# A change to a kernel

A Trainium2 kernel in Tile. Each change is traced through the code before it is run; then its result is given, and at the end why.

## The inputs

From the reference program:

~~~python
kernel_name = 'mk_adj_resnorm_d2_adj_128_db3c4a'
def setup_inputs(seed: int = 0):
    np.random.seed(seed)
    _w = jnp.asarray
    def _rec_inputs():
        import jax
        import jax.numpy as jnp
        _gk = jax.random.key(seed)
        x = -0.003407 + 1.001 * jax.random.normal(jax.random.fold_in(_gk, 1), (2708, 128), jnp.float32)
        _a = jax.random.bernoulli(jax.random.fold_in(_gk, 2), 0.0014771, (2708, 2708))
        _a = jnp.logical_or(_a, jnp.swapaxes(_a, -1, -2))
        _a = jnp.logical_or(_a, jnp.eye(2708, dtype=bool))
        _af = _a.astype(jnp.float32)
        _af = _af * jax.random.uniform(jax.random.fold_in(_gk, 3), (2708, 2708), jnp.float32, 0.05, 5.06092)
        adj = _af
        return x, adj
    x, adj = _rec_inputs()
    def _L0_gnn_setup():
        import jax, jax.numpy as jnp
        import numpy as np
        N = 1024
        D = 128
        H = 8
        key = jax.random.key(seed)
        ks = jax.random.split(key, 7)
        s = (D * H) ** (-0.5)
        return {'x': jax.random.normal(ks[0], (N, D), dtype=jnp.float32), 'spatial_encoding': jax.random.normal(ks[1], (N, N), dtype=jnp.float32), 'edge_encoding': jax.random.normal(ks[2], (N, N), dtype=jnp.float32), 'Wq': jax.random.normal(ks[3], (D * H, D), dtype=jnp.float32) * s, 'Wk': jax.random.normal(ks[4], (D * H, D), dtype=jnp.float32) * s, 'Wv': jax.random.normal(ks[5], (D * H, D), dtype=jnp.float32) * s, 'Wo': jax.random.normal(ks[6], (D, D * H), dtype=jnp.float32) * s}
    _L0_gnn_all = _L0_gnn_setup()
    _L0_gnn_in = {k: v for k, v in _L0_gnn_all.items() if k in ('Wq', 'Wk', 'Wv', 'Wo', )}
    del _L0_gnn_all
    def _L1_gnn_setup():
        import jax, jax.numpy as jnp
        import numpy as np
        N = 16384
        DIM_IN = 128
        DIM_OUT = 128
        HIDDEN = (DIM_IN + DIM_OUT) // 2
        def gcn(x, adj, W, b):
            return adj @ (x @ W) + b
        key = jax.random.key(seed)
        ks = jax.random.split(key, 8)
        s_in = 1.0 / np.sqrt(DIM_IN)
        s_h = 1.0 / np.sqrt(HIDDEN)
        return {'x': jax.random.normal(ks[0], (N, DIM_IN), dtype=jnp.float32), 'adj': jax.random.uniform(ks[1], (N, N), dtype=jnp.float32) * (1.0 / N), 'W2': jax.random.uniform(ks[2], (DIM_IN, HIDDEN), minval=-s_in, maxval=s_in, dtype=jnp.float32), 'b2': jnp.zeros((HIDDEN,), dtype=jnp.float32), 'W4': jax.random.uniform(ks[3], (HIDDEN, DIM_OUT), minval=-s_h, maxval=s_h, dtype=jnp.float32), 'b4': jnp.zeros((DIM_OUT,), dtype=jnp.float32), 'res_w': jax.random.uniform(ks[4], (DIM_OUT, HIDDEN), minval=-s_h, maxval=s_h, dtype=jnp.float32), 'res_b': jax.random.uniform(ks[5], (DIM_OUT,), minval=-s_h, maxval=s_h, dtype=jnp.float32)}
    _L1_gnn_all = _L1_gnn_setup()
    _L1_gnn_in = {k: v for k, v in _L1_gnn_all.items() if k in ('W2', 'b2', 'W4', 'b4', 'res_w', 'res_b', )}
    del _L1_gnn_all
    return {
        "x": x,
        "adj": adj,
        "L0_gnn_Wq": _L0_gnn_in["Wq"],
        "L0_gnn_Wk": _L0_gnn_in["Wk"],
        "L0_gnn_Wv": _L0_gnn_in["Wv"],
        "L0_gnn_Wo": _L0_gnn_in["Wo"],
        "L1_gnn_W2": _L1_gnn_in["W2"],
        "L1_gnn_b2": _L1_gnn_in["b2"],
        "L1_gnn_W4": _L1_gnn_in["W4"],
        "L1_gnn_b4": _L1_gnn_in["b4"],
        "L1_gnn_res_w": _L1_gnn_in["res_w"],
        "L1_gnn_res_b": _L1_gnn_in["res_b"],
    }
~~~

## The kernel

This version passes the check below. Parts that the changes do not touch are left out, as marked.

~~~python
from contextlib import ExitStack
import concourse.bass as bass
import concourse.tile as tile
from concourse import mybir
from concourse.bass import ds, ts
from concourse.masks import make_identity
from concourse._compat import with_exitstack
F32 = mybir.dt.float32
F32R = mybir.dt.float32r
I32 = mybir.dt.int32
AF = mybir.ActivationFunctionType
ALU = mybir.AluOpType
AX = mybir.AxisListType
PSUM = bass.MemoryType.PSUM
DRAM = bass.MemoryType.DRAM
P = 128
H = 8
GB = 4
NB = 512
QB = 452
VW = H + 1
SUM_LOW = 1e-6
SUM_HIGH = 1e30
NEAR_LOW = 1e-30
NEAR_HIGH = 1e18
EPS = 1e-5
def chunks(n, w):
    return [(i, min(w, n - i)) for i in range(0, n, w)]
def interleave(plan, blocks, short, amid=(), bufs=4, patience=0.1):
    SCORES, SAME_ROWS, AFTER_SHORT, SHOWN, PRODUCT, SHORT_PRODUCT, AGAIN, ADD, OVERLAP, COPY, MULTIPLY, HOP = (
        0.40, 0.2, 0.31, 0.15, 0.89, 0.96, 0.80, 1.04, 0.03, 0.56, 3.1, 0.12)
    EXP, EXP_ADDED, EXP_TILE = 0.07, 0.14, 0.37
    PROJECT, TAKE, SPLIT = 0.5, 0.36, 1.0
# ... lines 34 to 36 left out
    for i, (pieces, two, _) in enumerate(plan):
# ... lines 38 to 45 left out
    ready, summed, queue, sums, again = {}, {}, [], None, False
# ... lines 47 to 71 left out
        at, what = soon[0] if soon else min(starts)
# ... lines 73 to 82 left out
        again = False
# ... lines 84 to 110 left out
def ends_of(plan, short):
    last = {}
    for i, (pieces, two, _) in enumerate(plan):
        for m in [m for p in pieces for m, _ in p] + [two]:
            last[m] = i
    order = sorted(last, key=lambda m: (last[m], m != short, m))
    return order[0], order[-1]
@with_exitstack
def graph_attention_gcn(ctx: ExitStack, tc: tile.TileContext, x, xT, adj, adjT, adjP,
                        WqT, WkT, WvT, WoT, W2, b2, W4, b4, res_wT, res_b, out):
    nc = tc.nc
    N, D = x.shape
    R = N * D
    NG = D // GB
    MC = chunks(N, P)
    NM = len(MC)
    NBS = chunks(N, NB)
    QBS = chunks(N, QB)
    NU = NM - 1
    SHORT = MC[NU][1]
    assert SHORT <= 32
    TWO_EXP = (2, 3, 5, 8, 10, 12, 14, 17, 20)
    half_scale = 0.5 * D ** -0.5
    const = ctx.enter_context(tc.tile_pool(name="const", bufs=1))
    dram = ctx.enter_context(tc.tile_pool(name="dram", bufs=1, space=DRAM))
    ident = const.tile([P, P], F32, name="ident")
    make_identity(nc, ident)
    qs = dram.tile([4 * H, R], F32, name="qs")
    ks = dram.tile([2 * H, R], F32, name="ks")
    vs = dram.tile([R, H], F32, name="vs")
    os_ = dram.tile([H + 1, R], F32, name="os")
    near_exp = {(b, m): dram.tile([P, QB], F32, name=f"ne{b}_{m}") for b in range(len(QBS)) for m in TWO_EXP}
    ends = const.tile([P, 2, len(QBS) * len(TWO_EXP)], F32, name="ends")
    wo = const.tile([P, H, D], F32, name="wo")
    w2, w4 = (const.tile([P, P], F32, name=f"w{i}") for i in range(2))
    near0 = const.tile([P, N], F32, name="near0")
    ot0 = const.tile([P, H + 1, P], F32, name="ot0")
    x0 = const.tile([P, D], F32, name="x0")
    b2_sb, b4_sb, rb_sb, bias = (const.tile([P, 1], F32, name=f"b{i}") for i in range(4))
# ... lines 150 to 155 left out
    with ExitStack() as s:
        kept = s.enter_context(tc.tile_pool(name="kept", bufs=1))
        raw = s.enter_context(tc.tile_pool(name="raw", bufs=1))
        kpool = s.enter_context(tc.tile_pool(name="kpool", bufs=2))
        qpool = s.enter_context(tc.tile_pool(name="qpool", bufs=2))
        cols = s.enter_context(tc.tile_pool(name="cols", bufs=9))
        twos = s.enter_context(tc.tile_pool(name="twos", bufs=3))
        ecols = s.enter_context(tc.tile_pool(name="ecols", bufs=7))
        k_short = [kept.tile([P, P], F32R, name=f"k_short{i}") for i in range(2)]
        v_short = [kept.tile([P, P], F32, name=f"v_short{i}") for i in range(2)]
        vals = [kept.tile([P, NU, GB * VW], F32, name=f"vals{i}") for i in range(2)]
        v_first = [kept.tile([P, P], F32, name=f"v_first{i}") for i in range(2)]
# ... lines 168 to 178 left out
        for m in range(NU):
            if m not in TWO_EXP:
                pairs += [[(m, 0), (m, 1)], [(m, 2), (m, 3)]]
            elif left_over.index(m) % 2:
                m0 = left_over[left_over.index(m) - 1]
                pairs.append([(m0, 0 if m0 == NU else left_out[m0]), (m, left_out[m])])
        cuts = (0, 4, 6, 9, 12, 15, 19, 22, 26, len(pairs))
        plan = [(pairs[cuts[i] : cuts[i + 1]], m, [j for j in range(GB) if j != left_out[m]])
                for i, m in enumerate(TWO_EXP)]
        assert sum(len(pieces) for pieces, _, _ in plan) == 2 * (NU - len(TWO_EXP)) + 5
        assert max(len(pieces) for pieces, _, _ in plan) <= 4
        first_chunk, last_chunk = ends_of(plan, NU)
        assert NU not in (first_chunk, last_chunk)
        steps = [(g, b, i) for g in range(NG) for b in range(len(QBS)) for i in range(len(plan))]
        def chunks_of(tiles):
            (m, _), (m1, _) = tiles
            return m if m == m1 else (m, m1)
        loads = []
        for g in range(NG):
            for b in range(len(QBS)):
                for pieces, two, _ in plan:
                    for m in [chunks_of(p) for p in pieces] + [-1 - two]:
                        if (g, b, m) not in loads[-3:]:
                            loads.append((g, b, m))
        groups, raw_keys, values, queries, adj_cols, exp_cols, acc = {}, {}, {}, {}, {}, {}, {}
        def load_keys(g, h, queue=nc.sync):
            if h == 0:
                groups[g] = kpool.tile([P, NU, P], F32R, tag="k", name="k"), k_short[g % 2], vals[g % 2], v_short[g % 2]
                raw_keys[g] = raw.tile([P, N], F32R, tag="k_raw", name="k_raw")
            queue.dma_start(raw_keys[g][ds(2 * H * h, 2 * H), :].bitcast(F32), ks[:, ds((GB * g + h // 2) * N, N)])
        def order_keys(g, i, copy=nc.gpsimd.tensor_copy):
            t, (k, kz, _, _) = raw_keys[g], groups[g]
            if i < 8:
                n = P // 8
                copy(k[:, :, ts(i, n)], t[:, ts(i, n * NU)].rearrange("p (q c) -> p c q", c=NU))
            else:
                for j in range(GB):
                    r = ds(32 * j, 32)
                    copy(kz[r, ds(32 * j, SHORT)], t[r, ds(P * NU, SHORT)])
        def load_values(g, j):
            if j == 0:
                values[g] = raw.tile([P, GB, NU * H], F32, tag="v_raw", name="v_raw")
            vz = v_short[g % 2]
            r0 = (GB * g + j) * N
            nc.sync.dma_start(values[g][:, j, :], vs[ds(r0, P * NU), :].rearrange("(p c) e -> p (c e)", c=NU))
            nc.sync.dma_start(vz[ds(32 * j, SHORT), ds(32 * j, H)], vs[ds(r0 + P * NU, SHORT), :])
        def spread_values(g, j):
            to = vals[g % 2].rearrange("p c (j e) -> p j c e", e=VW)
            v = values[g][:, j, :].rearrange("p (c e) -> p c e", e=H)
            nc.gpsimd.tensor_copy(to[:, j, :, :H], v)
            nc.gpsimd.tensor_copy(v_first[g % 2][:, ds(32 * j, H)], v[:, first_chunk, :])
        def load_q(g, b, j, queue=nc.sync):
            n0, nw = QBS[b]
            if j == 0:
                queries[g, b] = qpool.tile([P, QB], F32R, tag="q", name="q")
            queue.dma_start(queries[g, b][ds(32 * j, 32), :nw].bitcast(F32), qs[:, ds((GB * g + j) * N + n0, nw)])
        chunk_rows = adjP.rearrange("(c p) n -> p c n", p=P)
        def load_adj(n, queue=nc.sync):
            g, b, m = loads[n]
            n0, nw = QBS[b]
            if isinstance(m, tuple):
                t = adj_cols[g, b, m] = twos.tile([P, 2, QB], F32, tag="two", name="two")
                x, x1 = ((i + 1) % NM for i in m)
                queue.dma_start(t[:, :, :nw], chunk_rows[:, ds(x, 2, step=x1 - x), ds(n0, nw)])
            elif m < 0 and g > 0:
                t = exp_cols[g, b, -1 - m] = ecols.tile([P, QB], F32, tag="ecol", name="ecol")
                queue.dma_start(t[:, :nw], near_exp[b, -1 - m][:, :nw])
            else:
                t = adj_cols[g, b, m] = cols.tile([P, QB], F32, tag="col", name="col")
                m = -1 - m if m < 0 else m
                queue.dma_start(t[:, :nw], chunk_rows[:, m + 1, ds(n0, nw)])
        ahead = 8
        epool = s.enter_context(tc.tile_pool(name="weights", bufs=5))
        ppool = s.enter_context(tc.tile_pool(name="products", bufs=4))
        opool = s.enter_context(tc.tile_pool(name="sums", bufs=2))
        proj = s.enter_context(tc.tile_pool(name="proj", bufs=1))
        ps = s.enter_context(tc.tile_pool(name="ps_s", bufs=2, space=PSUM))
        pq = s.enter_context(tc.tile_pool(name="ps_q", bufs=1, space=PSUM))
        pa = s.enter_context(tc.tile_pool(name="ps_a", bufs=1, space=PSUM))
        s.enter_context(tc.manual_schedule())
        projections = (WkT, ks), (WqT, qs), (WvT, vs)
        FIRST = 2
        assert GB * N <= P * P
        quarters = [(c, i, h) for c in range(FIRST, NM) for i in range(3) for h in range(4)]
        QW = 2 * P
        given = {}
        def flat(t, n=1):
            t = t.rearrange("p a b -> p (a b)")
            return t if n == 1 else t.rearrange("p (n w) -> p n w", n=n)
        def load_quarter(n):
            c, i, h = quarters[n]
            i0, mi = MC[c]
            if i == h == 0:
                given[c] = proj.tile([P, P], F32, tag="xc", name="xc")
                nc.sync.dma_start(given[c][:, :mi], xT[:, ds(i0, mi)])
            given[c, i, h] = proj.tile([P, QW], F32, tag="wc", name="wc")
            nc.sync.dma_start(given[c, i, h], projections[i][0][:, ts(h, QW)])
        def project(n):
            c, i, h = quarters[n]
            i0, mi = MC[c]
            dst = projections[i][1]
            pp = ps.tile([P, 2, NB], F32, tag="s", name="s")
            nc.tensor.matmul(pp[:mi, 0, :QW], given[c][:, :mi], given.pop((c, i, h)), start=True, stop=True)
            a = proj.tile([P, QW], F32, tag="pa", name="pa")[:mi]
            nc.vector.tensor_scalar_mul(a, pp[:mi, 0, :QW], half_scale if i == 1 else 1.0)
            def load():
                if n + 1 < len(quarters):
                    load_quarter(n + 1)
            if i == 2:
                to = dst.rearrange("(i g) e -> i (g e)", g=P)[ds(i0, mi), ts(h, QW)]
                return [lambda: nc.sync.dma_start(to, a), load]
            o = proj.tile([P, 2, QW], F32R, tag="pr", name="pr")[:mi]
            def split():
                nc.gpsimd.tensor_copy(o[:, 0], a)
                nc.gpsimd.tensor_sub(o[:, 1], a, o[:, 0].bitcast(F32))
            def store(l, at):
                nc.sync.dma_start(dst.rearrange("r (i g) -> i r g", g=P)[ds(i0, mi), ds(H * at + 2 * h, 2)],
                                  o[:, l].bitcast(F32).rearrange("p (e g) -> p e g", g=P))
            def stores(l):
                for at in (2 * l, 2 * l + 1) if i == 1 else (l,):
                    store(l, at)
            return [split, load, lambda: stores(0), lambda: stores(1)]
        first_w = flat(epool.tile([P, 8, QB], F32, tag="e", name="e"))
        first_x = flat(ppool.tile([P, 3, QB], F32, tag="w", name="w"))
        nc.sync.dma_start(first_x[:, : FIRST * P], xT[:, : FIRST * P])
        for i in range(3):
            nc.scalar.dma_start(first_w[:, ds(2 * NB * i, 2 * NB)], projections[i][0])
        for n in range(3):
            load_adj(n, nc.scalar)
        warm = ps.tile([P, 2, NB], F32, tag="s", name="s")
        for _ in range(8):
            nc.tensor.matmul(warm[:, 0, :P], ident, ident, start=True, stop=True)
        def project_all(c, i, o):
            f = half_scale if i == 1 else 1.0
            for h in range(2):
                pp = ps.tile([P, 2, NB], F32, tag="s", name="s")[:, 0]
                nc.tensor.matmul(pp, first_x[:, ts(c, P)], first_w[:, ts(2 * i + h, NB)], start=True, stop=True)
                r = ts(h, NB)
                if i == 2:
                    nc.scalar.copy(o[:, r], pp)
                    continue
                hi, lo = (o[:, ds(2 * NB * l + NB * h, NB)] for l in range(2))
                nc.scalar.mul(hi.bitcast(F32R), pp, f)
                nc.vector.scalar_tensor_tensor(lo.bitcast(F32R), pp, f, hi, ALU.mult, ALU.subtract)
        def put(o, c, i, rows, part=0, queue=nc.sync):
            r0, n = rows
            dst, r = projections[i][1], ds(c * P + r0, n)
            if i == 2:
                queue.dma_start(dst.rearrange("(i g) e -> i (g e)", g=P)[r], o[ds(r0, n), : 2 * NB])
                return
            l = part // 2 if i == 1 else part
            queue.dma_start(dst.rearrange("r (i g) -> i r g", g=P)[r, ts(part, H)],
                            o[ds(r0, n), ts(l, 2 * NB)].rearrange("p (e g) -> p e g", g=P))
        n_near = -(-((GB * N - 1) // P + 1) // 16) * 16
        assert n_near < P
        near_rows, far_rows, whole = (0, n_near), (n_near, P - n_near), (0, P)
        k0, q0 = (flat(epool.tile([P, 8, QB], F32, tag="e", name="e")) for _ in range(2))
        v0 = flat(ppool.tile([P, 3, QB], F32, tag="w", name="w"))
        project_all(0, 0, k0)
        for l in range(2):
            put(k0, 0, 0, near_rows, l)
        project_all(0, 1, q0)
        for part in range(4):
            put(q0, 0, 1, near_rows, part)
        for h in range(8):
            load_keys(0, h, nc.scalar if h in (1, 3) else nc.sync)
        project_all(0, 2, v0)
        put(v0, 0, 2, whole, queue=nc.scalar)
        for j in range(GB):
            load_q(0, 0, j)
        for n in range(3, 5):
            load_adj(n)
        for j in range(GB):
            load_values(0, j)
        for n in range(5, ahead):
            load_adj(n)
        for l in range(2):
            put(k0, 0, 0, far_rows, l)
        for part in range(4):
            put(q0, 0, 1, far_rows, part)
        load_quarter(0)
        k1, v1 = near0, wo.rearrange("g e f -> g (e f)")
        q1 = flat(epool.tile([P, 8, QB], F32, tag="e", name="e"))
        for i, o in enumerate((k1, q1, v1)):
            project_all(1, i, o)
        jobs = [lambda part=part: put(q1, 1, 1, whole, part) for part in range(4)]
        jobs += [lambda l=l: put(k1, 1, 0, whole, l) for l in range(2)]
        jobs += [lambda: put(v1, 1, 2, whole)]
        def order_first(c, copy):
            copy(groups[0][0][:, ds(c, 3), :], raw_keys[0][:, : P * NU].rearrange("p (q c) -> p c q", c=NU)[:, ds(c, 3), :])
        assert NU == 21
        for c, copy in ((0, nc.vector.tensor_copy), (3, nc.scalar.copy), (6, nc.gpsimd.tensor_copy), (9, nc.vector.tensor_copy),
# ... lines 371 to 375 left out
        def first_exp(b, m):
            nw = QBS[b][1]
            t = ecols.tile([P, QB], F32, tag="ecol", name="ecol")
            x = b * len(TWO_EXP) + TWO_EXP.index(m)
            nc.scalar.activation(t[:, :nw], adj_cols[0, b, -1 - m][:, :nw], AF.Exp, scale=2.0,
                                 accum_out=ends[:, 1, x : x + 1])
            nc.sync.dma_start(near_exp[b, m][:, :nw], t[:, :nw])
            exp_cols[0, b, m] = t
        def look_at_near(g, b, m):
            x = TWO_EXP.index(m)
            if (len(TWO_EXP) - 1 - x) // 2 == g - NG + 5:
                nc.vector.tensor_reduce(ends[:, 0, ds(b * len(TWO_EXP) + x, 1)], exp_cols[g, b, m][:, : QBS[b][1]],
                                        AX.X, ALU.min)
        def score(to, g, b, m, j):
            nw = QBS[b][1]
            k, kz, _, _ = groups[g]
            q = queries[g, b][:, :nw]
            if m == NU:
                nc.tensor.matmul(to[:, :nw], kz, q, start=True, stop=True)
            else:
                r = ds(32 * j, 32)
                nc.tensor.matmul(to[:, :nw], k[r, m, :], q[r], start=True, stop=True)
        def add_near(e, st, g, b, tiles, at):
            nw = QBS[b][1]
            m = chunks_of(tiles)
            a = adj_cols[g, b, m]
            a = a[:, :, :nw] if isinstance(m, tuple) else a[:, :nw].unsqueeze(1).to_broadcast([P, 2, nw])
            nc.vector.tensor_add(e[:, ds(at, 2), :nw], st[:, :, :nw], a)
        def add_up(g, b, m, tiles):
            nw = QBS[b][1]
            _, _, v, vz = groups[g]
            if m == first_chunk:
                acc[g, b] = pa.tile([P, NB], F32, tag="acc", name="acc")
# ... lines 409 to 421 left out
        def hand_on(g, b):
            n0, nw = QBS[b]
            o = opool.tile([P, QB], F32, tag="o", name="o")
            nc.vector.tensor_copy(o[:, :nw], acc.pop((g, b))[:, :nw])
            last = (g, b) == (NG - 1, len(QBS) - 1)
            def store(j):
                (nc.gpsimd if last else nc.sync).dma_start(os_[:, ds((GB * g + j) * N + n0, nw)], o[ds(32 * j, H + 1), :nw])
            stores = [lambda j=j: store(j) for j in range(GB)]
            while last and stores:
                stores.pop(0)()
            return stores
# ... lines 433 to 438 left out
        sums = []
        loaded = ahead
        for what, n, c, beside in interleave(plan, len(steps) // len(plan), NU, amid, bufs=5):
# ... lines 442 to 459 left out
            if c == 0:
# ... lines 461 to 479 left out
                e = epool.tile([P, 8, QB], F32, tag="e", name="e")
                sp = pq.tile([P, 3, NB], F32, tag="p", name="p")
                w = ppool.tile([P, 3, QB], F32, tag="w", name="w")
# ... lines 483 to 485 left out
            st = ps.tile([P, 2, NB], F32, tag="s", name="s")
# ... lines 487 to 495 left out
            if c == len(pieces) - 1:
                look_at_near(g, b, two)
                if n == len(steps) - 1:
                    quotient = opool.tile([P, QB], F32, tag="o", name="o")[:, :P]
# ... lines 500 to 505 left out
    keep = ctx.enter_context(tc.tile_pool(name="keep1", bufs=1))
    stat = ctx.enter_context(tc.tile_pool(name="stat", bufs=4))
    rw = keep.tile([P, P], F32, name="rw")
    eps = keep.tile([P, 1], F32, name="eps")
    n_fine = keep.tile([1, 1], I32, name="n_fine")
    def statistics(mv, y, w):
        st = stat.tile([P, nc.vector.BN_STATS_DIM], F32, tag="st", name="st")
        nc.vector.bn_stats(st[:w], y)
        nc.vector.bn_aggr(mv, st[:w])
    def layernorm(to, y, w):
        mv = stat.tile([P, nc.vector.BN_AGGR_DIM], F32, tag="mv", name="mv")
        statistics(mv[:w], y, w)
        sd = stat.tile([P, 1], F32, tag="sd", name="sd")
        nc.scalar.activation(sd[:w], mv[:w, 1:2], AF.Sqrt, bias=eps[:w])
        rs = stat.tile([P, 1], F32, tag="rs", name="rs")
        nc.vector.reciprocal(rs[:w], sd[:w])
        nc.vector.tensor_scalar(to, y, mv[:w, 0:1], rs[:w], ALU.subtract, ALU.mult)
    def finish(s):
        NR = 6
        one = s.enter_context(tc.tile_pool(name="one", bufs=1))
        two = s.enter_context(tc.tile_pool(name="two", bufs=2))
        sb = s.enter_context(tc.tile_pool(name="end", bufs=3))
        rpool = s.enter_context(tc.tile_pool(name="rows", bufs=NR))
        cols = s.enter_context(tc.tile_pool(name="near", bufs=20))
        turned = s.enter_context(tc.tile_pool(name="turned", bufs=1, space=PSUM))
        mixed = s.enter_context(tc.tile_pool(name="mixed", bufs=1, space=PSUM))
        wide = s.enter_context(tc.tile_pool(name="wide", bufs=1, space=PSUM))
        s.enter_context(tc.manual_schedule())
        x1 = one.tile([P, NM, D], F32, name="x1")
        hw = one.tile([P, NM, D], F32, name="hw")
        lhT = one.tile([P, N], F32, name="lhT")
        reach = one.tile([P, 2, NM], F32, name="reach")
        mvs = one.tile([P, NM, nc.vector.BN_AGGR_DIM], F32, name="mvs")
# ... lines 539 to 541 left out
        four = one.tile([P, 4, 32], F32, name="four")
        nc.gpsimd.memset(four, 0.0)
        given, rows, turns, made, near = {0: (ot0, x0)}, {0: near0}, {}, {}, {}
        accs = [wide.tile([P, NB], F32, tag=f"acc{k}", name="acc1") for k in range(len(NBS))]
        short_rounds = [5, 4, 3, 2], [1, 0]
        row_group = {k: r for ks in short_rounds for r, k in enumerate(ks)}
        WIDE = 3 * 32 + SHORT
        def load(c):
            i0, w = MC[c]
            ot = sb.tile([P, H + 1, P], F32, tag="ot", name="ot")
            nc.sync.dma_start(ot[:w], o3[ds(i0, w)])
            xt = sb.tile([P, D], F32, tag="xt", name="xt", bufs=4)
            if w < P:
                nc.gpsimd.memset(xt, 0.0)
            for r in range(1 if w == P else 4):
                nc.sync.dma_start(xt[ds(32 * r, w)], x[ds(i0, w), :])
            given[c] = ot, xt
        def load_rows(m):
            m0, mw = MC[m]
            rows[m] = rpool.tile([P, N], F32, tag="rows", name="rows")
            if mw == P:
                nc.sync.dma_start(rows[m], adjT[ds(m0, mw), :])
            for k, r in row_group.items() if mw < P else ():
                nc.sync.dma_start(rows[m][ds(32 * r, mw), ds(*NBS[k])], adjT[ds(m0, mw), ds(*NBS[k])])
        def divide(c):
            w, ot = MC[c][1], given[c][0] if c else ot0
            if c:
                rd = two.tile([P, P], F32, tag="rd", name="rd")
                nc.vector.reciprocal(rd[:w], ot[:w, H, :])
                nc.vector.tensor_mul(ot[:w, :H, :], ot[:w, :H, :], rd[:w].unsqueeze(1).to_broadcast([w, H, P]))
            for i, op in enumerate((ALU.min, ALU.max)):
                nc.vector.tensor_reduce(reach[:w, i, c : c + 1], ot[:w, H, :], AX.X, op)
        def turn(c, h):
            w, ot = MC[c][1], given[c][0]
            pt = turned.tile([P, 4, P], F32, tag="pt", name="pt")
            for e in range(4):
                nc.tensor.transpose(pt[:, e, :w], ot[:w, 4 * h + e, :], ident[:w, :w])
            turns[c, h] = two.tile([P, 4, P], F32, tag=f"oT{h}", name="oT")
            if w == P:
                nc.scalar.copy(turns[c, h], pt)
            else:
                nc.gpsimd.memset(turns[c, h], 0.0)
                nc.scalar.copy(turns[c, h].rearrange("p e (r i) -> p e r i", r=4)[:, :, :, :w],
                               pt[:, :, :w].unsqueeze(2).to_broadcast([P, 4, 4, w]))
        def mix(c):
            w = P if c < NM - 1 else WIDE
            made[c] = mixed.tile([P, NB], F32, tag="py", name="py")
            for e in range(H):
                nc.tensor.matmul(made[c][:w, :D], turns[c, e // 4][:, e % 4, :w], wo[:, e, :], start=(e == 0), stop=(e == H - 1))
        def add_x(c):
            w = P if c < NM - 1 else WIDE
            y = two.tile([P, D], F32, tag="y", name="y")
            nc.vector.tensor_add(y[:w], made.pop(c)[:w, :D], given.pop(c)[1][:w])
            statistics(mvs[:w, c, :], y[:w], w)
            sd = stat.tile([P, 1], F32, tag="sd", name="sd")
            nc.scalar.activation(sd[:w], mvs[:w, c, 1:2], AF.Sqrt, bias=eps[:w])
            rs = stat.tile([P, 1], F32, tag="rs", name="rs")
            nc.vector.reciprocal(rs[:w], sd[:w])
            nc.vector.tensor_scalar(x1[:w, c, :], y[:w], mvs[:w, c, 0:1], rs[:w], ALU.subtract, ALU.mult)
        def spread(m, ks):
            for k in ks:
                n0, nw = NBS[k]
                nc.tensor.matmul(accs[k][:, :nw], x1[:, m, :], (rows[m])[:, ds(n0, nw)], start=(m == 0), stop=False)
        def spread_short(ks, to, xs, first=(), last=False):
            for k in ks:
                n0, nw = NBS[k]
                r = ds(32 * row_group[k], SHORT)
                nc.tensor.matmul(to[k][:, :nw], xs[r, NM - 1, :], rows[NM - 1][r, ds(n0, nw)], start=k in first, stop=last)
        NK = len(NBS)
        resident = {0, *range(NM - NR, NM)}
        wanted = [(k, m) for k in range(NK) for m in range(NM) if m not in resident]
        def fetch(n=1):
            for k, m in wanted[:n]:
                (n0, nw), (m0, mw) = NBS[k], MC[m]
                near[k, m] = cols.tile([P, NB], F32, tag="near", name="near")
                nc.sync.dma_start(near[k, m][:mw, :nw], adjT[ds(m0, mw), ds(n0, nw)])
            del wanted[:n]
# ... lines 619 to 652 left out
        def take(k):
            nw = NBS[k][1]
            summed[k] = two.tile([P, NB], F32, tag="summed", name="summed")
            (nc.vector.tensor_copy if k % 2 else nc.scalar.copy)(summed[k][:, :nw], accs[k][:, :nw])
        def hidden(k):
            n0, nw = NBS[k]
            pl = turned.tile([P, NB], F32, tag="pt", name="pl")
            nc.tensor.matmul(pl[:, :nw], w2, summed.pop(k)[:, :nw], start=True, stop=True)
            nc.vector.tensor_scalar(lhT[:, ds(n0, nw)], pl[:, :nw], b2_sb, None, ALU.add)
        def hidden_values(k):
            cs = block_chunks[k]
            ph = mixed.tile([P, 4, P], F32, tag="py", name="ph")
# ... lines 665 to 677 left out
        def begin(k):
            sums2[k] = wide.tile([P, NB], F32, tag=f"acc{NK - 1 - k}", name="acc2")
        def collect(k, ms, first, last):
            n0, nw = NBS[k]
            if first:
                begin(k)
            for i, m in enumerate(ms):
                mw = MC[m][1]
                t = rows[m][:mw, ds(n0, nw)] if m in resident else near.pop((k, m))[:mw, :nw]
                nc.tensor.matmul(sums2[k][:, :nw], hw[:mw, m, :], t, start=(first and i == 0), stop=False)
                fetch()
            if last:
                nc.tensor.matmul(sums2[k][:, :nw], rw, lhT[:, ds(n0, nw)], start=False, stop=True)
        embeds = {}
        def embed(k):
            nw = NBS[k][1]
            embeds[k] = two.tile([P, NB], F32, tag="eT", name="eT")
            nc.vector.tensor_scalar(embeds[k][:, :nw], sums2.pop(k)[:, :nw], bias, None, ALU.add)
        def results(k):
            n0, nw = NBS[k]
            cs, eT = block_chunks[k], embeds.pop(k)
            pe = turned.tile([P, 4, P], F32, tag="pt", name="pe")
# ... lines 700 to 702 left out
            y, o = (two.tile([P, 4, D], F32, tag=t, name=t) for t in ("y4", "o4"))
            mv = stat.tile([P, 4, nc.vector.BN_AGGR_DIM], F32, tag="mv4", name="mv4")
# ... lines 705 to 708 left out
            sds, rss = (stat.tile([P, 4], F32, tag=t, name=t) for t in ("sd4", "rs4"))
# ... lines 710 to 720 left out
        def judge():
            fine = one.tile([P, 5], F32, name="fine")
            finite = one.tile([P, NM * nc.vector.BN_AGGR_DIM], F32, name="finite")
# ... lines 724 to 727 left out
            for i, (a, way, limit, op) in enumerate(bounds):
                end = one.tile([P, 1], F32, name=f"end{i}")
                nc.vector.tensor_reduce(end, a, AX.X, way)
                nc.vector.tensor_scalar(fine[:, 1 + i : 2 + i], end, limit, None, op)
            every, ones = (one.tile([P, 1], F32, name=n) for n in ("every", "ones"))
            nc.vector.tensor_reduce(every, fine, AX.X, ALU.min)
            nc.gpsimd.memset(ones, 1.0)
            def settle():
                pf = mixed.tile([P, NB], F32, tag="py", name="pf")
                nc.tensor.matmul(pf[:1, :1], every, ones, start=True, stop=True)
                nc.vector.tensor_copy(n_fine, pf[:1, :1])
# ... lines 739 to 763 left out
        for ks in short_rounds:
# ... lines 765 to 777 left out
    def again(keep):
        x1, xw, hw, ys = (keep.tile([P, NM, D], F32, name=n) for n in ("x1", "xw", "hw", "ys"))
        lhT = keep.tile([P, N], F32, name="lhT")
        nc.gpsimd.memset(ys[:, NM - 1, :], 0.0)
        mvs = keep.tile([P, NM, nc.vector.BN_AGGR_DIM], F32, name="mvs")
        nc.gpsimd.memset(mvs, 1.0)
        def layer0_out(sb, ps, pa):
            o3 = os_.rearrange("e (i g) -> i e g", g=P)
            given, turned, made = {}, {}, {}
            def load(c):
                i0, w = MC[c]
                ot = sb.tile([P, H + 1, P], F32, tag="ot", name="ot")
                nc.sync.dma_start(ot[:w], o3[ds(i0, w)])
                xt = sb.tile([P, D], F32, tag="xt", name="xt")
                nc.sync.dma_start(xt[:w], x[ds(i0, w), :])
                given[c] = ot, xt
            def divide(c):
                w, ot = MC[c][1], given[c][0]
                rd = sb.tile([P, P], F32, tag="rd", name="rd")
                nc.vector.reciprocal(rd[:w], ot[:w, H, :])
                on = sb.tile([P, H, P], F32, tag="on", name="on")
                nc.vector.tensor_mul(on[:w], ot[:w, :H, :], rd[:w].unsqueeze(1).to_broadcast([w, H, P]))
                pt = ps.tile([P, H, P], F32, tag="wide", name="pt")
                for e in range(H):
                    nc.tensor.transpose(pt[:, e, :w], on[:w, e, :], ident[:w, :w])
                turned[c] = sb.tile([P, H, P], F32, tag="oT", name="oT")
                nc.scalar.copy(turned[c][:, :, :w], pt[:, :, :w])
            def project(c):
                w, oT = MC[c][1], turned.pop(c)
                made[c] = pa.tile([P, NB], F32, tag="py", name="py", bufs=2)
                for e in range(H):
                    nc.tensor.matmul(made[c][:w, :D], oT[:, e, :w], wo[:, e, :], start=(e == 0), stop=(e == H - 1))
            def add_x(c):
                w = MC[c][1]
                nc.vector.tensor_add(ys[:w, c, :], made.pop(c)[:w, :D], given.pop(c)[1][:w])
                statistics(mvs[:w, c, :], ys[:w, c, :], w)
# ... lines 814 to 824 left out
            sd, rs = (sb.tile([P, NM], F32, tag=n, name=n) for n in ("sds", "rss"))
            nc.scalar.activation(sd, mvs[:, :, 1], AF.Sqrt, bias=eps)
            nc.vector.reciprocal(rs, sd)
            for c0 in range(0, NM, 4):
                cs = range(c0, min(c0 + 4, NM))
                px = pa.tile([P, 4, P], F32, tag="px", name="px")
                x1T = sb.tile([P, 4, P], F32, tag="x1T", name="x1T")
                pw = pa.tile([P, 4, P], F32, tag="pw", name="pw")
# ... lines 833 to 846 left out
        def layer1(s, cols):
            sb = s.enter_context(tc.tile_pool(name="sb2", bufs=3))
            ps = s.enter_context(tc.tile_pool(name="ps2", bufs=2, space=PSUM))
            pa = s.enter_context(tc.tile_pool(name="pa2", bufs=2, space=PSUM))
            def propagate(src, n0, nw, last=None):
                acc = ps.tile([P, NB], F32, tag="wide", name="acc1")
                for m, (m0, mw) in enumerate(MC):
                    t = cols.tile([P, NB], F32, tag="col", name="col1")
                    nc.sync.dma_start(t[:mw, :nw], adjT[ds(m0, mw), ds(n0, nw)])
                    nc.tensor.matmul(acc[:, :nw], src[:mw, m, :], t[:mw, :nw], start=(m == 0),
                                     stop=(last is None and m == NM - 1))
                if last is not None:
                    nc.tensor.matmul(acc[:, :nw], *last, start=False, stop=True)
                return acc
            for n0, nw in NBS:
                acc = propagate(xw, n0, nw)
                nc.vector.tensor_scalar(lhT[:, ds(n0, nw)], acc[:, :nw], b2_sb, None, ALU.add)
                for i, w in chunks(nw, P):
                    ph = pa.tile([P, NB], F32, tag="narrow", name="ph")
                    nc.tensor.matmul(ph[:w, :D], lhT[:, ds(n0 + i, w)], w4, start=True, stop=True)
                    nc.scalar.copy(hw[:w, (n0 + i) // P, :], ph[:w, :D])
            for n0, nw in NBS:
                acc = propagate(hw, n0, nw, (rw, lhT[:, ds(n0, nw)]))
                eT = sb.tile([P, NB], F32, tag="eT", name="eT")
                nc.vector.tensor_scalar(eT[:, :nw], acc[:, :nw], bias, None, ALU.add)
                for i, w in chunks(nw, P):
                    pe = pa.tile([P, NB], F32, tag="narrow", name="pe")
                    nc.tensor.transpose(pe[:w, :D], eT[:, ds(i, w)], ident)
                    y = sb.tile([P, D], F32, tag="y", name="y1")
                    nc.vector.tensor_add(y[:w], pe[:w, :D], x1[:w, (n0 + i) // P, :])
                    o = sb.tile([P, D], F32, tag="xo", name="xo")
                    layernorm(o[:w], y[:w], w)
                    nc.sync.dma_start(out[ds(n0 + i, w), :], o[:w])
        def rest():
            with ExitStack() as s:
                cols = s.enter_context(tc.tile_pool(name="cols1", bufs=24))
                with ExitStack() as t:
                    sb = t.enter_context(tc.tile_pool(name="sb1", bufs=3))
                    ps = t.enter_context(tc.tile_pool(name="ps1", bufs=2, space=PSUM))
                    pa = t.enter_context(tc.tile_pool(name="psa", bufs=1, space=PSUM))
                    t.enter_context(tc.manual_schedule())
                    layer0_out(sb, ps, pa)
                layer1(s, cols)
        rest()
    rows_fine = nc.values_load(n_fine, min_val=0, max_val=P)
    with tc.If(rows_fine < P):
        with ExitStack() as t:
            attention_with_maxima(t, tc, qs, ks, vs, os_, adj, adjT, ident)
        with ExitStack() as t:
            again(t.enter_context(tc.tile_pool(name="keep2", bufs=1)))
def attention_with_maxima(ctx, tc, qs, ks, vs, os_, adj, adjT, ident):
    nc = tc.nc
    N = adj.shape[0]
    R = qs.shape[1]
    MC, NBS = chunks(N, P), chunks(N, NB)
    NM = len(MC)
    row = ctx.enter_context(tc.tile_pool(name="m_row", bufs=2))
    col = ctx.enter_context(tc.tile_pool(name="m_col", bufs=2))
    sb = ctx.enter_context(tc.tile_pool(name="m_sb", bufs=1))
    ep = ctx.enter_context(tc.tile_pool(name="m_e", bufs=2))
    ps = ctx.enter_context(tc.tile_pool(name="m_ps", bufs=2, space=PSUM))
    pa = ctx.enter_context(tc.tile_pool(name="m_pa", bufs=1, space=PSUM))
    with tc.For_i(0, R // N // GB) as g:
        k, kl = (sb.tile([P, N], F32, name=n) for n in ("m_k", "m_kl"))
        q, ql = (sb.tile([P, N], F32, name=n) for n in ("m_q", "m_ql"))
# ... lines 912 to 924 left out
        v = sb.tile([P, NM, P], F32, name="m_v")
# ... lines 926 to 929 left out
        for n0, nw in NBS:
            neg = sb.tile([P, NB // P, P], F32, name="m_neg")
            nc.gpsimd.memset(neg, 0.0)
            for c, (i, w) in enumerate(chunks(nw, P)):
                near = row.tile([P, N], F32, name="m_near")
                nc.sync.dma_start(near[:w], adj[ds(n0 + i, w), :])
                part = sb.tile([P, GB, len(NBS)], F32, name="m_part")
                for m, (m0, mw) in enumerate(NBS):
                    for j in range(GB):
                        st = ps.tile([P, NB], F32, name="m_s")
                        nc.tensor.matmul(st[:w, :mw], q[ds(32 * j, H), ds(n0 + i, w)],
                                         k[ds(32 * j, H), ds(m0, mw)], start=True, stop=True)
                        u = ep.tile([P, NB], F32, name="m_u")
# ... lines 943 to 946 left out
            pn = pa.tile([P, NB], F32, name="m_pn")
            for c, (i, w) in enumerate(chunks(nw, P)):
                nc.tensor.transpose(pn[:, ds(i, w)], neg[:w, c, :], ident[:w, :w])
            qn = sb.tile([P, NB], F32, name="m_qn")
            nc.vector.tensor_add(qn[:, :nw], pn[:, :nw], q[:, ds(n0, nw)])
            acc = pa.tile([P, NB], F32, name="m_acc")
            for m, (m0, mw) in enumerate(MC):
                near = col.tile([P, NB], F32, name="m_cols")
                nc.sync.dma_start(near[:mw, :nw], adjT[ds(m0, mw), ds(n0, nw)])
                for j in range(GB):
                    st = ps.tile([P, NB], F32, name="m_s")
                    nc.tensor.matmul(st[:mw, :nw], kl[ds(32 * j, H + 1), ds(m0, mw)],
                                     qn[ds(32 * j, H + 1), :nw], start=True, stop=True)
                    e = ep.tile([P, NB], F32, name="m_w")
# ... lines 961 to 964 left out
            o = sb.tile([P, NB], F32, name="m_o")
# ... lines 966 to 968 left out
def kernel(x, adj, L0_gnn_Wq, L0_gnn_Wk, L0_gnn_Wv, L0_gnn_Wo, L1_gnn_W2, L1_gnn_b2,
# ... lines 970 to 978 left out
    def by_head(w):
        return np.asarray(w).reshape(d, H, d).transpose(2, 1, 0).reshape(d, H * d)
# ... lines 981 to 999 left out
    for name, a in given.items():
        a = np.ascontiguousarray(a)
        arrays[f"in_{name}"] = a
        args[name] = nc.dram_tensor(f"in_{name}", a.shape, mybir.dt.from_np(a.dtype), kind="ExternalInput").ap()
    args["out"] = nc.dram_tensor("out_0", x.shape, F32, kind="ExternalOutput").ap()
# ... lines 1005 to 1009 left out
~~~

## The check

Each version is built for the chip and then run in the instruction-level simulator with its race detector on. The run must end, and the outputs must be finite and agree with the reference within bounds. A version can fail by a data race, a semaphore race, a deadlock, NaN or inf, wrong values, a read of memory that it has not written, or a refusal by the build. The simulator fills memory that was never written with NaN and refuses most reads of bytes that still belong to an earlier tile. Tile gives a tile its slot at its first write; tiles of one tag take their slots in the order in which the code first writes them, while other ready work may be reordered; a deadlock over slots is found when the kernel is built.

## Change 1, to the kernel above

~~~diff
--- before.py
+++ after.py
@@ -202,10 +202,11 @@
                             loads.append((g, b, m))
         groups, raw_keys, values, queries, adj_cols, exp_cols, acc = {}, {}, {}, {}, {}, {}, {}
         def load_keys(g, h, queue=nc.sync):
+            j, copy_of = (0, 2, 0, 2, 1, 3, 1, 3)[h], h // 2 % 2
             if h == 0:
                 groups[g] = kpool.tile([P, NU, P], F32R, tag="k", name="k"), k_short[g % 2], vals[g % 2], v_short[g % 2]
                 raw_keys[g] = raw.tile([P, N], F32R, tag="k_raw", name="k_raw")
-            queue.dma_start(raw_keys[g][ds(2 * H * h, 2 * H), :].bitcast(F32), ks[:, ds((GB * g + h // 2) * N, N)])
+            queue.dma_start(raw_keys[g][ds(32 * j + copy_of, 2 * H, step=2), :].bitcast(F32), ks[:, ds((GB * g + j) * N, N)])
         def order_keys(g, i, copy=nc.gpsimd.tensor_copy):
             t, (k, kz, _, _) = raw_keys[g], groups[g]
             if i < 8:
@@ -227,11 +228,15 @@
             v = values[g][:, j, :].rearrange("p (c e) -> p c e", e=H)
             nc.gpsimd.tensor_copy(to[:, j, :, :H], v)
             nc.gpsimd.tensor_copy(v_first[g % 2][:, ds(32 * j, H)], v[:, first_chunk, :])
-        def load_q(g, b, j, queue=nc.sync):
+        def load_q(g, b, j, half=None, queue=nc.sync):
             n0, nw = QBS[b]
-            if j == 0:
+            if j == 0 and not half:
                 queries[g, b] = qpool.tile([P, QB], F32R, tag="q", name="q")
-            queue.dma_start(queries[g, b][ds(32 * j, 32), :nw].bitcast(F32), qs[:, ds((GB * g + j) * N + n0, nw)])
+            to, at = queries[g, b], ds((GB * g + j) * N + n0, nw)
+            if half is None:
+                queue.dma_start(to[ds(32 * j, 32), :nw].bitcast(F32), qs[:, at])
+            else:
+                queue.dma_start(to[ds(32 * j + 2 * H * half, 2 * H), :nw].bitcast(F32), qs[: 2 * H, at])
         chunk_rows = adjP.rearrange("(c p) n -> p c n", p=P)
         def load_adj(n, queue=nc.sync):
             g, b, m = loads[n]
@@ -291,17 +296,20 @@
             def split():
                 nc.gpsimd.tensor_copy(o[:, 0], a)
                 nc.gpsimd.tensor_sub(o[:, 1], a, o[:, 0].bitcast(F32))
-            def store(l, at):
-                nc.sync.dma_start(dst.rearrange("r (i g) -> i r g", g=P)[ds(i0, mi), ds(H * at + 2 * h, 2)],
+            def store(l, rows):
+                nc.sync.dma_start(dst.rearrange("r (i g) -> i r g", g=P)[ds(i0, mi), rows],
                                   o[:, l].bitcast(F32).rearrange("p (e g) -> p e g", g=P))
             def stores(l):
-                for at in (2 * l, 2 * l + 1) if i == 1 else (l,):
-                    store(l, at)
+                if i == 1:
+                    for again in range(2):
+                        store(l, ds(2 * H * again + 4 * h + l, 2, step=2))
+                else:
+                    store(l, ds(H * l + 2 * h, 2))
             return [split, load, lambda: stores(0), lambda: stores(1)]
         first_w = flat(epool.tile([P, 8, QB], F32, tag="e", name="e"))
         first_x = flat(ppool.tile([P, 3, QB], F32, tag="w", name="w"))
         nc.sync.dma_start(first_x[:, : FIRST * P], xT[:, : FIRST * P])
-        for i in range(3):
+        for i in (1, 0, 2):
             nc.scalar.dma_start(first_w[:, ds(2 * NB * i, 2 * NB)], projections[i][0])
         for n in range(3):
             load_adj(n, nc.scalar)
@@ -311,7 +319,12 @@
         def project_all(c, i, o):
             f = half_scale if i == 1 else 1.0
             for h in range(2):
-                pp = ps.tile([P, 2, NB], F32, tag="s", name="s")[:, 0]
+                if i == 1:
+                    pp = ps.tile([P, 2, NB], F32, tag="s", name="s")[:, 0]
+                elif h:
+                    pp = pa.tile([P, NB], F32, tag="acc", name="acc")
+                else:
+                    pp = pq.tile([P, 3, NB], F32, tag="p", name="p")[:, 0]
                 nc.tensor.matmul(pp, first_x[:, ts(c, P)], first_w[:, ts(2 * i + h, NB)], start=True, stop=True)
                 r = ts(h, NB)
                 if i == 2:
@@ -326,41 +339,51 @@
             if i == 2:
                 queue.dma_start(dst.rearrange("(i g) e -> i (g e)", g=P)[r], o[ds(r0, n), : 2 * NB])
                 return
-            l = part // 2 if i == 1 else part
-            queue.dma_start(dst.rearrange("r (i g) -> i r g", g=P)[r, ts(part, H)],
+            l = part % 2
+            rows = ds(2 * H * (part // 2) + l, H, step=2) if i == 1 else ts(l, H)
+            queue.dma_start(dst.rearrange("r (i g) -> i r g", g=P)[r, rows],
                             o[ds(r0, n), ts(l, 2 * NB)].rearrange("p (e g) -> p e g", g=P))
         n_near = -(-((GB * N - 1) // P + 1) // 16) * 16
         assert n_near < P
         near_rows, far_rows, whole = (0, n_near), (n_near, P - n_near), (0, P)
         k0, q0 = (flat(epool.tile([P, 8, QB], F32, tag="e", name="e")) for _ in range(2))
         v0 = flat(ppool.tile([P, 3, QB], F32, tag="w", name="w"))
+        project_all(0, 1, q0)
+        for l in range(2):
+            put(q0, 0, 1, near_rows, l)
         project_all(0, 0, k0)
         for l in range(2):
             put(k0, 0, 0, near_rows, l)
-        project_all(0, 1, q0)
-        for part in range(4):
-            put(q0, 0, 1, near_rows, part)
+        project_all(0, 2, v0)
+        k1, v1 = near0, wo.rearrange("g e f -> g (e f)")
+        q1 = flat(epool.tile([P, 8, QB], F32, tag="e", name="e"))
+        project_all(1, 1, q1)
+        for j in range(3):
+            for half in range(2):
+                load_q(0, 0, j, half)
         for h in range(8):
-            load_keys(0, h, nc.scalar if h in (1, 3) else nc.sync)
-        project_all(0, 2, v0)
-        put(v0, 0, 2, whole, queue=nc.scalar)
-        for j in range(GB):
-            load_q(0, 0, j)
+            load_keys(0, h, nc.scalar if h % 2 else nc.sync)
+        for half in range(2):
+            load_q(0, 0, 3, half)
+        project_all(1, 0, k1)
+        project_all(1, 2, v1)
         for n in range(3, 5):
+            load_adj(n)
+        put(v0, 0, 2, whole)
+        for n in range(5, ahead):
             load_adj(n)
         for j in range(GB):
             load_values(0, j)
-        for n in range(5, ahead):
-            load_adj(n)
         for l in range(2):
             put(k0, 0, 0, far_rows, l)
-        for part in range(4):
-            put(q0, 0, 1, far_rows, part)
+        for l in range(2):
+            put(q0, 0, 1, far_rows, l)
+        for l in range(2):
+            put(q0, 0, 1, whole, 2 + l)
         load_quarter(0)
-        k1, v1 = near0, wo.rearrange("g e f -> g (e f)")
-        q1 = flat(epool.tile([P, 8, QB], F32, tag="e", name="e"))
-        for i, o in enumerate((k1, q1, v1)):
-            project_all(1, i, o)
+        warm = ps.tile([P, 2, NB], F32, tag="s", name="s")
+        for _ in range(9):
+            nc.tensor.matmul(warm[:, 0, :P], ident, ident, start=True, stop=True)
         jobs = [lambda part=part: put(q1, 1, 1, whole, part) for part in range(4)]
         jobs += [lambda l=l: put(k1, 1, 0, whole, l) for l in range(2)]
         jobs += [lambda: put(v1, 1, 2, whole)]
~~~

### Trace

1. Hunks, in order.
- `load_keys`: head `j` and `copy_of` are remapped. The SBUF destination becomes `ds(32*j + copy_of, 16, step=2)` on partitions of `k_raw`.
- `load_q`: a new `half` form writes 16 partitions of `q` from `qs[:16]`.
- `store`/`stores`: the `qs` rows become stride 2; the `ks` rows are unchanged.
- The `first_w` loads are issued in order 1, 0, 2.
- `project_all`: for i≠1 the PSUM tile comes from tag "acc" (`pa`) or tag "p" (`pq`), both bufs=1.
- `put`: the `qs` rows become `ds(16*(part//2)+l, 8, step=2)`.
- Prologue: reordered, chunk 1 is projected earlier, `q` is loaded by halves, `put(v0)` moves to sync, and nine more warm-up matmuls are added.

2. Does the contraction still pair correctly?
- Before, the `q` rows of a head were hi, hi, lo, lo (8 each), and the `k` rows were hi, lo, hi, lo. That gave all four products.
- After, `qs` row 16a+2e+l holds part l of element e, for a = 0, 1.
- `ks` row r is hi of e=r for r<8 and lo of e=r−8 for r≥8. It lands on partition 32j+2r+copy.
- Partition 2e+c (e<8) pairs k hi_e with q row 2e+c, that is part c of e. Partition 16+2e+c pairs k lo_e with q row 16+2e+c, part c of e.
- All four products appear once each, so `score` is unchanged in value.
- `kz` is copied by 32-partition blocks and follows the same layout.

3. `load_keys` trips:
- h=0 gives j=0, copy 0; h=1 gives j=2, copy 0; h=2 gives j=0, copy 1; h=3 gives j=2, copy 1.
- h=4 gives j=1, copy 0; h=5 gives j=3, copy 0; h=6 gives j=1, copy 1; h=7 gives j=3, copy 1.
- All eight pairs occur. h=0 writes partitions 0, 2, …, 30, and h=7 writes 97, …, 127.
- All 128 partitions are written once, and none lies past 127.

4. Is a partition step of 2 legal on a DMA's SBUF side?
- The Trainium skill, "SBUF — State Buffer", demands a one-row step on dim 0 for compute engines, and refers DMA to its own rule.
- The Trainium skill, "DMA: Bandwidth & Descriptors", states that the partition is taken from dim 0 only, and warns against partition steps in later dims.
- Here the step sits in dim 0, and the second dim is a contiguous run of 2708 elements inside the row. That is the form the rule permits.
- Source and destination are both [16, 2708] fp32 after the bitcast, so there is no cast and sync and scalar can issue it.
- The compute readers (`order_keys`, `order_first`) use unit partition steps.

5. Do interleaved writes to `k_raw` race? h=0 and h=2 are both on sync and touch even and odd partitions of 0..31. h=1 and h=3 are on scalar and touch 64..95. The bytes are disjoint. The copies out of `raw_keys` read what these eight wrote, and Tile makes each wait on the writers whose bytes it reads.

6. `stores` for i=1 at quarter h:
- `o[:, l]` holds elements 2h and 2h+1, which belong on rows 16·again + 4h + l and that row +2.
- `ds(16*again + 4h + l, 2, step=2)` gives exactly these. At h=0, l=0 the rows are 0, 2. At h=3, l=1, again=1 they are 29, 31, within 32.
- `put` agrees: part 0 writes rows 0, 2, …, 14, part 1 writes 1, …, 15, part 2 writes 16, …, 30 and part 3 writes 17, …, 31, with l = part % 2.
- For i=0, parts are 0 and 1, so `ts(l, H)` is as before. The rebinding of `rows` comes after `r0, n = rows`.

7. First `q` load.
- n_near: (4·2708−1)//128 + 1 = 85, rounded up to 96. Flat columns written are 0..12287.
- `load_q(0,0,3,half)` reads columns 8124..8575 of rows 0..15, which parts 0 and 1 wrote before it.
- Both halves read rows 0..15, equal in content to rows 16..31.
- The tile is allocated at j=0 with half 0, and not again at half 1. With `half=None` it is allocated as before.
- The earlier calls to `load_q` pass no positional queue in the printed lines. The main-loop calls are left out.
- `load_keys(0, ·)` reads `ks` columns up to 10831, inside the near rows written just above.

8. Later `q` loads read 32 rows. Rows 16..31 of chunk 0 come from `put(q0, 0, 1, whole, 2 + l)`, over all 128 nodes. Rows 0..15 of the far nodes come from `put(..., far_rows, l)`. Both are written in the prologue, before any main-loop load. Chunk 1 comes from the unchanged `jobs`.

9. Values: `put(v0, 0, 2, whole)` still precedes `load_values(0, j)`, which reads `vs` rows up to 10831 of the 16384 written. The same queue gives no completion order; the DRAM tile's read-after-write dependency from Tile supplies the wait.

10. PSUM.
- The pools hold "s" 2×2 banks, "p" 3 banks and "acc" 1 bank: 8 banks, with shapes unchanged.
- The prologue uses "p" and "acc" in order k0, v0, k1, v1, one slot each. Each tile is released after its scalar and vector readers, which precede the next matmul in code order.
- For k0 at h=0, the matmul writes `p[:,0]`, then `scalar.mul`, then `scalar_tensor_tensor` reads `pp` and `hi`. It waits on `hi`, so the two engines do not meet in the bank.
- Each matmul has start=True and N=512, one bank.
- The main loop's first "acc" and "p" tiles follow v1's copies.
- The new `warm` writes an "s" tile with no reader, and is released after its ninth matmul.

11. SBUF slots. Tag "e" (bufs 5) holds first_w, q0, k0 and q1, which is 4. Tag "w" (bufs 4) holds first_x and v0. The counts are as before.

12. Queue cycles under `manual_schedule`.
- The scalar key loads (odd h) wait on the `ks` puts on sync. Those wait on the k0 projection, whose scalar multiplies come earlier in scalar's stream.
- `project_all(1,0,k1)` on scalar comes after those loads, and nothing earlier on sync needs it.
- The sync `load_q` waits on the q0 puts above it. Every wait points backwards in code order.
- `near0` and `wo` are still written by projection before the jobs read them.

13. The deciding lines of `attention_with_maxima` that load `qs` and `ks` (912 to 924) are left out. That branch runs only if `rows_fine < P`, and steps 2 and 6 leave the main path's sums unchanged. `add_up`, `interleave` and `judge` are also partly left out.

14. Weighing. No fault was found in the printed lines: the layout pairs correctly, every read has an earlier writer, and slots and banks suffice. The riskiest new access is the stride-2 partition write in `load_keys`. It is closed by the step lying in dim 0 of `ds(32 * j + copy_of, 2 * H, step=2)` and by its disjoint, complete coverage of the partitions. The forecast is a pass. The residual risks are a refusal of that pattern at build, or a race report on the interleaved writes.

Verdict before the run: it passes the check (chance of passing: 70 in 100).

### Result

The version passed the check.

## Why change 1 passed

A near version failed with a data race:

~~~text
PsumBankConflict: PSUM bank conflict (core 0): PE WRITE(s_324) and the earlier PE WRITE(s_324) both use PSUM bank 2, partitions 0-31, and nothing orders them: the earlier instruction is PE instruction #27 and engine PE is only synchronized with PE instructions through #18. PSUM collision: two Tensor Engine matmuls from different row tiles (stationary operands at SBUF partitions 0 and 64, tiling mode 32x128) write the same PSUM bank quadrant (partitions 0-127 and 0-127) without ordering. The PE array runs different row tiles of one tiling mode concurrently; on trn2 this is NRT error 1004 (PSUM_COLLISION) at 4 or more fp32 columns per matmul and silently wrong sums at 1-2 columns.
[cut]
~~~

From that version to this one:

~~~diff
--- before.py
+++ after.py
@@ -383,9 +383,6 @@
         load_quarter(0)
         warm = ps.tile([P, 2, NB], F32, tag="s", name="s")
-        for _ in range(6):
+        for _ in range(9):
             nc.tensor.matmul(warm[:, 0, :P], ident, ident, start=True, stop=True)
-        for j in (0, 2, 1, 3):
-            r = ds(32 * j, 32)
-            nc.tensor.matmul(warm[:, 0, :QB], raw_keys[0][r, :P], raw_keys[0][r, :QB], start=True, stop=True)
         jobs = [lambda part=part: put(q1, 1, 1, whole, part) for part in range(4)]
         jobs += [lambda l=l: put(k1, 1, 0, whole, l) for l in range(2)]
~~~

The lines that decided the run are the second warm-up on tag "s". The near version added four matmuls on `raw_keys[0][r, :P]` with `r = ds(32 * j, 32)`, j in order 0, 2, 1, 3, all into `warm[:, 0, :QB]`. The first two have stationary operands at partitions 0 and 64, as the message names. Both write `s_324`, bank 2, with queue order only between them.

The rule comes from the message and from the Trainium skill, "PSUM — Partial Sum Buffer": different row tiles of one tiling mode run concurrently and may not write the same bank quadrant unsynchronised; on trn2 this raises error 1004 at 4 or more fp32 columns per matmul, and these matmuls have 452.

This version has only `nc.tensor.matmul(warm[:, 0, :P], ident, ident, start=True, stop=True)`, nine times. `ident` spans all 128 partitions, so all nine use one row tile and complete in program order. `score` also uses row tiles, `k[r, m, :]`; its calls are left out, so their banks cannot be read here; the run reported no collision.

The riskiest remaining access is `ds(32 * j + copy_of, 2 * H, step=2)`. The step lies in dim 0, the eight trips cover 128 partitions once, and partition 2e+c meets `qs` row 2e+c. The build and simulator accept it; on a chip it is not run.

The trace in hindsight. Steps 2 to 4 decided the forecast: the pairing of hi and lo rows, the full partition coverage, and the step in dim 0. Step 10 closed `warm` on its slot alone and did not test row tiles; the full-partition `ident` operands close that risk. Step 7 rested on left-out main-loop calls of `load_q`, step 13 on left-out lines of `attention_with_maxima` and on the branch not being taken. The result settles both doubts of step 14 for the build and simulator, not for the chip. It does not show whether the fallback still reads the reordered `qs` correctly.

To carry over. When adding matmuls into one PSUM tile, warm-ups with unread output included, check the start partition and height of each stationary operand: 32-row operands at different start partitions are different row tiles, and if they are of one tiling mode and write the same bank quadrant they need separate banks, or a wait or an explicit drain between them.
